# A change to a kernel

A Trainium2 kernel in raw Bass. Each change is traced through the code before it is run; then its result is given, and at the end why.

## The inputs

From the reference program:

~~~python
kernel_name = 'mk_macaron_d1_jaxref_r8_043eac'
_drawn_inputs = setup_inputs
def setup_inputs(seed: int=0):
    np.random.seed(seed)
    _w = jnp.asarray
    def _L0_attn_setup():
        import jax, jax.numpy as jnp
        import numpy as np
        from jax import lax
        N_EMBD = 128
        N_HEAD = 16
        HEAD_DIM = N_EMBD // N_HEAD
        EPS = 1e-06
        B, T = (4, 256)
        def _feature_map(x):
            return jax.nn.elu(x) + 1.0
        key = jax.random.key(seed)
        ks = jax.random.split(key, 5)
        scale = 1.0 / np.sqrt(N_EMBD)
        return {'x': jax.random.normal(ks[0], (B, T, N_EMBD), jnp.float32), 'W_attn': jax.random.normal(ks[1], (N_EMBD, 3 * N_EMBD), jnp.float32) * scale, 'b_attn': jax.random.normal(ks[2], (3 * N_EMBD,), jnp.float32) * 0.01, 'W_proj': jax.random.normal(ks[3], (N_EMBD, N_EMBD), jnp.float32) * scale, 'b_proj': jax.random.normal(ks[4], (N_EMBD,), jnp.float32) * 0.01}
    _L0_attn_in = _L0_attn_setup()
    def _L0_ffn_setup():
        import jax, jax.numpy as jnp
        import numpy as np
        B, S = (4, 64)
        H = 128
        I = 352
        E = 8
        K = 2
        IS = 176
        key = jax.random.key(seed)
        ks = jax.random.split(key, 8)
        def init(k, shape, fan_in):
            return (jax.random.normal(k, shape, jnp.float32) / np.sqrt(fan_in)).astype(jnp.float32)
        return {'hidden_states': jax.random.normal(ks[0], (B, S, H), jnp.float32), 'gate_w': init(ks[1], (H, E), H), 'Wg': init(ks[2], (E, H, I), H), 'Wu': init(ks[3], (E, H, I), H), 'Wd': init(ks[4], (E, I, H), I), 'Sg': init(ks[5], (H, IS), H), 'Su': init(ks[6], (H, IS), H), 'Sd': init(ks[7], (IS, H), IS)}
    _L0_ffn_in = _L0_ffn_setup()
    _d = {'L0_attn_x': _L0_attn_in['x'], 'L0_attn_W_attn': _L0_attn_in['W_attn'], 'L0_attn_b_attn': _L0_attn_in['b_attn'], 'L0_attn_W_proj': _L0_attn_in['W_proj'], 'L0_attn_b_proj': _L0_attn_in['b_proj'], 'L0_ffn_gate_w': _L0_ffn_in['gate_w'], 'L0_ffn_Wg': _L0_ffn_in['Wg'], 'L0_ffn_Wu': _L0_ffn_in['Wu'], 'L0_ffn_Wd': _L0_ffn_in['Wd'], 'L0_ffn_Sg': _L0_ffn_in['Sg'], 'L0_ffn_Su': _L0_ffn_in['Su'], 'L0_ffn_Sd': _L0_ffn_in['Sd']}
    _x0 = _d['L0_attn_x']
    _d['L0_attn_x'] = jax.random.normal(jax.random.fold_in(jax.random.key(seed), 1), (32, 256, 128), dtype=_x0.dtype)
    del _x0
    return _d
def setup_inputs(seed=0):
    import zlib
    import numpy as np
    out = dict(_drawn_inputs(seed))
    spreads = {}
    factors = {'L0_attn_b_attn': 3.526, 'L0_attn_b_proj': 3.795}
    for name, (base, spread) in spreads.items():
        noise = np.random.default_rng([zlib.crc32(name.encode()), seed]).standard_normal(out[name].shape)
        drawn = base * np.exp(spread * noise) if base else spread * noise
        out[name] = jnp.asarray(drawn.astype(out[name].dtype))
    for name, factor in factors.items():
        out[name] = (out[name] * factor).astype(out[name].dtype)
    return out
~~~

## The kernel

This version passes the check below. Parts that the changes do not touch are left out, as marked.

~~~python
import math
from contextlib import ExitStack
import concourse.bass as bass
from concourse import mybir
F32, F16, I32, U32 = mybir.dt.float32, mybir.dt.float16, mybir.dt.int32, mybir.dt.uint32
ALU = mybir.AluOpType
ACT = mybir.ActivationFunctionType
AX = mybir.AxisListType
P = 128
D = 128
E = 8
K = 2
FI = 352
FS = 176
B, S = 32, 256
T = B * S
TILE = P
NJ = 4
GT = NJ * TILE
NG = T // GT
HEADS, HD = 16, 8
BLK = 256
# ... lines 23 to 33 left out
SX, SWT, SH, SBIAS = 10, 8, 2, 10
# ... lines 35 to 39 left out
VD = HD + 1
KW = HEADS * HD
KVW = KW * VD
# ... lines 43 to 48 left out
def macaron(nc, x, w_attn, b_attn, w_proj, b_proj, gate_w, wg, wu, wd, sg, su, sd, out):
    ctx = ExitStack()
    with ctx:
        def sb(name, shape, dt=F32):
            return ctx.enter_context(nc.sbuf_tensor(name, shape, dt))
        def ps(name, shape, dt=F32):
            return ctx.enter_context(nc.psum_tensor(name, shape, dt))
        def sem(name):
            return ctx.enter_context(nc.semaphore(name))
        routed = nc.dram_tensor("routed_rows", (ROWS, WORDS), F32).ap()
        result = nc.dram_tensor("expert_results", (K * T, D), F32).ap()
        X = sb("X", [P, T // P * D])
        PR = sb("PR", [P, NG * NJ * K])
# ... lines 62 to 64 left out
        GW = sb("GW", [P, 2, E], F16)
        SGW = sb("SGW", [P, 2, FS], F16)
        SUW = sb("SUW", [P, 2, FS], F16)
        SDW = sb("SDW", [SW, SC * D])
        AW = sb("AW", [P, 3 * D])
        PW = sb("PW", [P, D])
        WSIZE = E * NC * D
        space = sb("space", [P, 3 * WSIZE])
        expert_w = [space[:, w * WSIZE:(w + 1) * WSIZE] for w in range(3)]
        taken = [0]
        def reused(pattern, **sizes):
            n, at = 1, taken[0]
            for size in sizes.values():
# ... lines 78 to 84 stand in the diff
        bias = sb("bias", [P, 4 * D], F16)
        rows_a = sb("rows_a", [P, P], F16)
        rows_p = sb("rows_p", [P, P], F16)
        ident = sb("ident", [P, P], F16)
        ident32 = sb("ident32", [P, P])
        exp_shift = sb("exp_shift", [P, 1])
        before = sb("before", [P, P], F16)
        ones16 = sb("ones16", [P, P], F16)
        upto = sb("upto", [P, P])
        ones32 = sb("ones32", [P, P])
# ... lines 95 to 108 left out
        xT = [sb(f"xT{u}", [P, 2, GT], F16) for u in range(2)]
# ... lines 110 to 119 left out
        ssil = sb("ssil", [SW, SC, GT])
        hidden = [sb(f"hidden{u}", [SW, SC, GT]) for u in range(2)]
# ... lines 122 to 139 left out
        eh32 = [sb(f"eh32{u}", [P, NC * BLK]) for u in range(2)]
        ehT = [sb(f"ehT{u}", [P, 2, NC, BLK], F16) for u in range(2)]
        ey = [sb(f"ey{u}", [P, HALVES, D]) for u in range(2)]
        places = sb("places", [P, NBLK * HALVES])
        eidx = [sb(f"eidx{u}", [P, HALVES], U32) for u in range(2)]
        carrier = sb("carrier", [P, 2])
        ticket = sb("ticket", [P, ROWS_AHEAD])
        YL = [reused("p (j k d) -> p j k d", j=NJ, k=K, d=D) for u in range(LAST)]
# ... lines 148 to 159 stand in the diff
        def bank(n, m=1):
            return PSUM[:, 512 * n:512 * (n + m)]
        PT = bank(0).bitcast(F16)
        PL = bank(1)
        PG = [bank(3), bank(4)]
# ... lines 165 to 170 stand in the diff
        PE_T = bank(7).bitcast(F16)
        PE_Y = bank(6)
        PTAB = bank(7)
        SUM_BEFORE, SUM_ALL, SUM_UPTO = PTAB[:, 0:P], PTAB[:, P:P + 1], PTAB[:, P + 8:P + 9]
        SUM_OFFSET, SUM_EXPERT = PTAB[:, 256:256 + NBLK], PTAB[:, 384:384 + NBLK]
        s_small_weights, s_first_tokens, s_tokens = sem("s_small_weights"), sem("s_first_tokens"), sem("s_tokens")
        s_filled, s_constants, s_weights_low, s_weights_high = sem("s_filled"), sem("s_constants"), sem("s_weights_low"), sem("s_weights_high")
        s_expert_weights, s_bias_zeroed = [sem(f"s_expert_weights{w}") for w in range(3)], sem("s_bias_zeroed")
        s_phase = sem("s_phase")
        s_gates_high, s_gates_low = sem("s_gates_high"), sem("s_gates_low")
        s_norm_high, s_norm_low, s_norm_turned, s_xT = sem("s_norm_high"), sem("s_norm_low"), sem("s_norm_turned"), sem("s_xT")
        s_logits, s_chosen, s_positions, s_placed_rows = sem("s_logits"), sem("s_chosen"), sem("s_positions"), sem("s_placed_rows")
        s_margin, s_tanh = sem("s_margin"), sem("s_tanh")
        s_shared_gates, s_shared_ups, s_shared_silu, s_shared_hidden, s_shared_out, s_shared_added = (
            sem("s_shared_gates"), sem("s_shared_ups"), sem("s_shared_silu"), sem("s_shared_hidden"), sem("s_shared_out"), sem("s_shared_added"))
        s_scattered = [sem(f"s_scattered{v}") for v in range(ROWS_AHEAD)]
        s_row_words, s_second_tokens = sem("s_row_words"), sem("s_second_tokens")
        s_row_ends, s_padded, s_tables = sem("s_row_ends"), sem("s_padded"), sem("s_tables")
        s_fresh, s_fresh_turned, s_fresh_T, s_fresh_sums = sem("s_fresh"), sem("s_fresh_turned"), sem("s_fresh_T"), sem("s_fresh_sums")
        s_offsets, s_offsets_turned, s_offsets_T, s_block_sums = (
            sem("s_offsets"), sem("s_offsets_turned"), sem("s_offsets_T"), sem("s_block_sums"))
        s_block_rows = [sem(f"s_block_rows{v}") for v in range(XE)]
        s_block_turned, s_block_T, s_block_products, s_block_silu, s_block_hidden, s_block_high, s_block_low, s_block_out, s_block_results, s_block_places = (
            sem("s_block_turned"), sem("s_block_T"), sem("s_block_products"), sem("s_block_silu"), sem("s_block_hidden"), sem("s_block_high"), sem("s_block_low"),
            sem("s_block_out"), sem("s_block_results"), sem("s_block_places"))
        s_carrier = sem("s_carrier")
        s_ticket = sem("s_ticket")
        s_results = [sem("s_results0"), sem("s_results1")]
        s_YL = [sem(f"s_YL{u}") for u in range(LAST)]
        s_combined, s_weighed, s_deviations = sem("s_combined"), sem("s_weighed"), sem("s_deviations")
        s_attn_rows, s_attn_turned, s_xaT = sem("s_attn_rows"), sem("s_attn_turned"), sem("s_xaT")
        s_qkv_products, s_qkv_parts, s_features, s_outer, s_running_sums, s_sums_read = (
# ... lines 203 to 208 stand in the diff
                eng.wait_ge(s, v)
        def phase_end(eng, n):
            eng.drain().then_inc(s_phase, 1)
            eng.wait_ge(s_phase, PHASES * n)
        def pairs(eng, first, last, step, tail=2, head=2):
            for n in range(first, first + head):
                step(n, n % 2)
            with eng.Fori(0, (last - first - head - tail) // 2) as i:
                step(i * 2 + (first + head), 0)
                step(i * 2 + (first + head + 1), 1)
            for n in range(last - tail, last):
                step(n, n % 2)
        def fours(eng, first, last, step):
            for n in range(first, first + XE):
                step(n, n % XE)
            with eng.Fori(0, (last - first - 2 * XE) // XE) as i:
                for v in range(XE):
                    step(i * XE + (first + XE + v), v)
            for n in range(last - XE, last):
# ... lines 228 to 247 left out
        def rest_of(m):
            return {-2: (MERGED, MERGED + 1), -1: (MERGED + 2,), 0: (MERGED + 3,)}.get(m, ()) if isinstance(m, int) else ()
# ... lines 250 to 253 left out
        def weight_parts(w, b):
            if not isinstance(w, int) or w < 2:
# ... lines 256 to 263 left out
        def X3(n):
            return X[:, cols(n, GT)].rearrange("p (j d) -> p j d", j=NJ)
        block = ctx.enter_context(nc.Block())
        @block.sync
        def _(sp):
            def tokens(ap, g):
                return ap[g * GT:(g + 1) * GT, :].rearrange("(j p) d -> p j d", p=P)
# ... lines 271 to 296 left out
            def pads(f):
                wait(sp, s_row_ends, f + 1)
# ... lines 299 to 305 left out
            def load_block(f):
                def step(n, v):
                    if isinstance(n, int) and n == (f + 1) * NBLK - 1:
# ... lines 309 to 312 left out
                    wait(sp, s_block_T, n - (XE - 1))
                    wait(sp, s_block_places, n - (XE - 1))
                    if isinstance(m, int) and m < XE:
# ... lines 316 to 321 left out
            def results(g):
                return result[bass.ds(g * (GT * K), GT * K), :].rearrange("(p j k) d -> p j k d", p=P, k=K)
            def load_last(g, u):
                sp.dma_start(YL[u], results(g)).then_inc(s_YL[u], 16)
            def store(g):
                sp.wait_ge(s_combined, g + (NG + 1))
                sp.dma_start(out[bass.ds(g * GT, GT), :].rearrange("(j p) d -> p j d", p=P), X3(g)).then_inc(s_stored, 16)
            def landed(f, g):
                if not isinstance(g, int):
# ... lines 331 to 334 left out
            def merged(f, g, u):
                landed(f, g)
                load_last(g, u)
                if f and (not isinstance(g, int) or g >= 2):
# ... lines 339 to 384 left out
        def _(pool):
# ... lines 386 to 388 left out
            pool.memset(rows_a[:, :], 0.0)
            pool.memset(rows_p[:, :], 0.0)
            pool.memset(ones32[:, :], 1.0)
            pool.memset(ident[:, :], 0.0)
            pool.memset(ident32[:, :], 0.0)
            pool.memset(exp_shift[:, :], SF * math.log(2.0) - 1.0)
            pool.memset(is_row[:, :], 0.0)
# ... lines 396 to 401 stand in the diff
            pool.memset(rows_a[0:2, :], 2.0 ** (SF - SBIAS))
            pool.memset(rows_p[0:2, :], 2.0 ** -SBIAS)
            pool.drain().then_inc(s_filled, 1)
            pool.affine_select(out=ident[:, :], in_=ident[:, :], compare_op=ALU.not_equal, fill=1.0, base=0,
                               pattern=[[-1, P]], channel_multiplier=1)
            pool.affine_select(out=ident32[:, :], in_=ident32[:, :], compare_op=ALU.not_equal, fill=1.0, base=0,
                               pattern=[[-1, P]], channel_multiplier=1)
            pool.affine_select(out=before[:, :], in_=ones16[:, :], compare_op=ALU.is_gt, fill=0.0, base=0,
                               pattern=[[1, P]], channel_multiplier=-1)
            pool.affine_select(out=upto[:, :], in_=ones32[:, :], compare_op=ALU.is_ge, fill=0.0, base=0,
# ... lines 412 to 417 stand in the diff
                      allow_small_or_imprecise_dtypes=True)
            pool.iota(region0[:, :], [[REGION, E]], base=0, channel_multiplier=0,
                      allow_small_or_imprecise_dtypes=True)
            pool.iota(block_row[:, :], [[BLK, NBLK]], base=0, channel_multiplier=0,
                      allow_small_or_imprecise_dtypes=True)
            for v in range(ROWS_AHEAD):
                pool.iota(row[v][:, :, WORDS - 2], [[K, NJ]], base=(v if v < 3 else v - ROWS_AHEAD) * K * GT, channel_multiplier=K * NJ,
                          allow_small_or_imprecise_dtypes=True)
            pool.drain().then_inc(s_constants, 1)
            def scatter(n, u):
                pool.wait_ge(s_placed_rows, n + 1)
                pool.wait_ge(s_row_words, n + 1)
                pool.tensor_tensor(ticket[:, u:u + 1], ones32[:, 0:1], ones32[:, 0:1], ALU.mult).then_inc(s_ticket, 1)
# ... lines 431 to 434 left out
            def results(n, u):
                if isinstance(n, int) and n in (NBLK - 1, 2 * NBLK - 1):
                    pool.drain().then_inc(s_carrier, 1)
                    return
                pool.wait_ge(s_block_results, n + 1)
                pool.tensor_tensor(carrier[:, u:u + 1], ones32[:, 0:1], ones32[:, 0:1], ALU.mult).then_inc(s_carrier, 1)
                for h in range(HALVES):
                    pool.indirect_dma_start(result, bass.IndirectOffsetOnAxis(ap=eidx[u][:, h:h + 1], axis=0),
                                            ey[u][:, h, :], None, bounds_check=K * T - 1, oob_is_err=False
                                            ).then_inc(s_results[u], 16)
# ... lines 445 to 451 stand in the diff
                pool.wait_ge(s_weighed, g - (MERGED - 1))
                for k in range(K):
                    pool.tensor_tensor(X3(g), X3(g), YL[g % LAST][:, :, k, :], ALU.add)
                    last = pool.drain()
                last.then_inc(s_combined, 1)
            def row_low(n, u):
                pool.wait_ge(s_norm_high, n + 1)
                pool.tensor_tensor(row[u][:, :, D // 2:D].bitcast(F16), xn[:, 0, :, :],
                                   row[u][:, :, 0:D // 2].bitcast(F16), ALU.subtract).then_inc(s_norm_low, 1)
            for f in range(2):
# ... lines 462 to 464 left out
                else:
                    def step(m, u, route, attend, ready, settle):
                        if attend:
                            pool.wait_ge(s_deviations, m + (NG + 3))
                            outer(m + 1, 1, 0)
                        if attend:
# ... lines 471 to 473 left out
                        if ready:
# ... lines 475 to 490 left out
        def _(act):
            def part(dst, src):
                return act.activation(dst, src, ACT.Copy, scale=float(2 ** SWT))
            def expert_weights(w, b):
                if not isinstance(w, int):
# ... lines 496 to 499 left out
                for dst, src in weight_parts(w, b):
                    last = part(dst[0], src)
                last.then_inc(s_weights_high, 1)
            def normalize(dst, slot, g):
                xs = X3(g)
                for j in range(NJ):
                    last = act.activation(dst[:, j, :], xs[:, j, :], ACT.Identity, scale=rstd[:, slot, j:j + 1],
                                          bias=shift[:, slot, j:j + 1])
                return last
            def norm_first(g, v, known):
                act.wait_ge(s_deviations, known)
                wait(act, s_norm_low, g)
                normalize(PXN, v, g)
                act.drain()
            def high_first(g, v):
                wait(act, s_scattered[v], (g - v) * (16 * K * NJ // ROWS_AHEAD))
                act.activation(row[v][:, :, 0:D // 2].bitcast(F16), PXN, ACT.Copy).then_inc(s_norm_high, 1)
# ... lines 517 to 520 left out
            def high(n, u, g):
                act.wait_ge(s_scattered[u], (g - u) * (16 * K * NJ // 2) + 16 * K * NJ * NG // ROWS_AHEAD)
                act.activation(row[u][:, :, 0:D // 2].bitcast(F16), xn[:, 0, :, :], ACT.Copy).then_inc(s_norm_high, 1)
            def evacuate(n, u):
                act.wait_ge(s_norm_turned, n + 1)
                act.activation(xT[u][:, :, :], PT[:, :].rearrange("p (a t) -> p a t", a=2), ACT.Copy).then_inc(s_xT, 1)
# ... lines 527 to 533 left out
            def words(n, v, g, added=None):
# ... lines 535 to 537 left out
                act.activation(row[v][:, :, WORDS - 1], which[:, :, 0], ACT.Copy)
                if added is not None:
                    residual(added)
                if not isinstance(n, int) or n >= ROWS_AHEAD:
                    act.activation(row[v][:, :, WORDS - 2], row[v][:, :, WORDS - 2], ACT.Copy,
                                   bias=float((2 if ffn[0] else ROWS_AHEAD) * K * GT))
                act.drain()
                pr = PR[:, cols(g, NJ * K)].rearrange("p (j k) -> p j k", k=K)
                for k in range(K):
                    last = act.activation(pr[:, :, k], th[:, :], ACT.Copy, scale=0.5 - k, bias=0.5)
                last.then_inc(s_row_words, 1)
            def norm_attention(m):
                act.wait_ge(s_deviations, m + (NG + 1))
                normalize(xn[:, 1, :, :], 1, m).then_inc(s_attn_rows, 1)
            def norm_evacuate(m):
                act.wait_ge(s_attn_turned, m + 1)
                act.activation(xaT[:, :], PT32[:, :], ACT.Copy).then_inc(s_xaT, 1)
            def features(m, q):
# ... lines 556 to 564 stand in the diff
                    for j in range(NJ):
                        y = YL[g % LAST][:, j, k, :]
                        last = act.activation(y, y, ACT.Copy, scale=PR[:, cols(g, NJ * K, j * K + k, 1)])
                last.then_inc(s_weighed, 1)
            def residual(m):
                act.activation(X[:, bass.ds((m + 1) * GT - GT, GT)], POS[1], ACT.Copy).then_inc(s_attention_added, 1)
            def y_evacuate(m):
                act.wait_ge(s_y_turned, m + 1)
                act.activation(yaT[:, :], PT32[:, :], ACT.Copy).then_inc(s_yaT, 1)
# ... lines 574 to 577 left out
            def hi(n, u):
                act.wait_ge(s_block_hidden, n + 1)
                act.activation(ehT[u][:, 0, :, :], eh32[u][:, :].rearrange("p (c t) -> p c t", c=NC), ACT.Copy
                               ).then_inc(s_block_high, 1)
            def results(n, u):
                act.wait_ge(s_block_out, n + 1)
                wait(act, s_results[u], res_value(n, u))
                wait(act, s_carrier, n - 1)
                act.activation(eidx[u][:, :], places[:, cols(n - ffn[0] * NBLK, HALVES)], ACT.Copy)
                act.activation(ey[u][:, :, :], PE_Y[:, 0:BLK].rearrange("p (h d) -> p h d", h=HALVES), ACT.Copy,
# ... lines 588 to 615 left out
            def attention_weights():
                act.activation(bias[:, :], bias_f[:, :], ACT.Copy, scale=2.0 ** SBIAS).then_inc(s_weights_high, 1)
            def first_ffn(n, v, i=None, b=None):
                u = v % 2
                edge = isinstance(n, int)
# ... lines 621 to 643 left out
            def streams(m, u, route, attend, ready, settle):
# ... lines 645 to 650 left out
                if settle:
                    shared_silu(n - 1, 0)
                if ready and not (isinstance(m, int) and m == -2):
                    norm_attention(m + 2)
                if settle:
                    shared_silu(n - 1, 1)
                if route:
                    norm(n, u, m)
# ... lines 659 to 670 stand in the diff
                    weigh(g)
            ffn[0] = 0
            act.wait_ge(s_small_weights, 16 * 11)
            act.wait_ge(s_weights_low, 1)
            o = 0
            for w, n in ((GW, E), (SGW, FS), (SUW, FS)):
                last = part(w[:, 0, :], small_w[:, o:o + n])
                o += n
            last.then_inc(s_gates_high, 1)
# ... lines 680 to 691 left out
        def _(pe):
# ... lines 693 to 696 left out
            def transpose_group(src, s):
                for part in range(2):
                    for j in range(NJ):
                        mm = pe.transpose(PT[:, part * GT + j * P:part * GT + (j + 1) * P], src(part, j), ident[:, :])
                mm.then_inc(s, 1)
            def transposes(n, u, m=None, ready=False):
                pe.wait_ge(s_norm_low, n + 1)
                if m is None:
                    wait(pe, s_xT, n)
                elif ready:
                    pe.wait_ge(s_xaT, m + 3)
# ... lines 708 to 716 stand in the diff
                        mm = pe.matmul(PL[:, j * 2 * E:(j + 1) * 2 * E], xT[u][:, a, t], GW[:, :, :], start=(a == 0), stop=(a == 1))
                mm.then_inc(s_logits, 1)
            def gate_up(n, u, c):
                gates, ups = PS[ffn[0]][c]
                w = slice(c * SW, (c + 1) * SW)
                xh = [xT[u][:, a, :] for a in range(2)]
                if c == 1:
                    pe.wait_ge(s_shared_silu, n * UNITS + 1)
# ... lines 725 to 728 left out
            def gates(n, u):
                wait(pe, s_shared_silu, n * UNITS)
# ... lines 731 to 734 left out
            def ups(n, u):
                wait(pe, s_shared_hidden, n * UNITS)
# ... lines 737 to 740 left out
            def positions(n):
                pe.wait_ge(s_chosen, n + 1)
                pos = PL[:, 64:64 + (NJ + 1) * E]
                ch = chosen[:, :, :].rearrange("p j e -> p (j e)")
                pe.matmul(pos[:, 0:NJ * E], before[:, :], ch, start=True, stop=False, skip_group_check=True)
                for d in range(1, NJ + 1):
                    mm = pe.matmul(pos[:, d * E:(NJ + 1) * E], ones16[:, :], ch[:, 0:(NJ + 1 - d) * E], start=False,
                                   stop=(d == NJ), skip_group_check=True)
                mm.then_inc(s_positions, 1)
# ... lines 750 to 763 left out
            def down(n, u, m=None):
                pe.wait_ge(s_shared_hidden, n * UNITS + UNITS)
                if m is None:
                    wait(pe, s_shared_added, n)
                else:
                    pe.wait_ge(s_attention_added, m + 1)
                for j in range(NJ):
                    t = slice(j * P, (j + 1) * P)
                    for c in range(SC):
                        mm = pe.matmul(POS[ffn[0]][:, j * D:(j + 1) * D], hidden[u][:, c, t], SDW[:, c * D:(c + 1) * D],
                                       start=(c == 0), stop=(c == SC - 1))
                mm.then_inc(s_shared_out, 1)
            def attention_transposes(m):
                pe.wait_ge(s_attn_rows, m + 1)
                if not isinstance(m, int) or m > 1:
                    pe.wait_ge(s_yaT, m - 1)
                else:
                    wait(pe, s_xaT, m)
                for j in range(NJ):
                    mm = pe.transpose(PT32[:, j * P:(j + 1) * P], xn[:, 1, j, :], ident32[:, :])
                mm.then_inc(s_attn_turned, 1)
            def qkv_products(m, q, a):
                j = 2 * q + a
                if q == 0:
                    pe.wait_ge(s_xaT, m + 1)
                    if not isinstance(m, int) or m > 2:
                        pe.wait_ge(s_shared_hidden, (m + (NG - 2)) * UNITS)
                    else:
                        wait(pe, s_qkv_parts, m * 2)
                        wait(pe, s_features, m * 2)
                else:
                    pe.wait_ge(s_qkv_parts, m * 2 + 1)
                    pe.wait_ge(s_features, m * 2 + 1)
                t = slice(j * P, (j + 1) * P)
                pe.matmul(PG[a][:, 0:3 * D], rows_a[:, :], bias[:, 0:3 * D], start=True, stop=False)
                pe.matmul(PG[a][:, 0:3 * D], xaT[:, t], AW[:, :], start=False, stop=True).then_inc(s_qkv_products, 1)
            def running_sums(m, q, a):
# ... lines 801 to 815 stand in the diff
                    pe.wait_ge(s_xT, m + NG)
                else:
                    pe.wait_ge(s_xaT, m + 2)
                for j in range(NJ):
                    mm = pe.transpose(PT32[:, j * P:(j + 1) * P], y32[:, j, :], ident32[:, :])
                mm.then_inc(s_y_turned, 1)
            def project(m):
                if not isinstance(m, int) or m > 1:
                    pe.wait_ge(s_shared_added, m + (NG - 1))
                else:
                    wait(pe, s_attention_added, m)
                pe.matmul(POS[1], rows_p[:, :], bias[:, 3 * D:4 * D].rearrange("p (j d) -> p j d", j=1).to_broadcast([P, NJ, D]),
                          start=True, stop=False)
                pe.matmul(POS[1], ident32[:, :], X[:, cols(m, GT)], start=False, stop=False)
                pe.wait_ge(s_yaT, m + 1)
                for j in range(NJ):
                    t = slice(j * P, (j + 1) * P)
                    mm = pe.matmul(POS[1][:, j * D:(j + 1) * D], yaT[:, t], PW[:, :], start=False, stop=(j == NJ - 1))
                mm.then_inc(s_projected, 1)
            def block_transposes(n, v):
                pe.wait_ge(s_block_rows[v], (n - v) * (16 // XE) + 16)
                wait(pe, s_block_T, n)
                for part in range(2):
                    for h in range(HALVES):
                        at = part * BLK + h * P
                        mm = pe.transpose(PE_T[:, at:at + P],
                                          xe[v][:, h, part * D // 2:(part + 1) * D // 2].bitcast(F16), ident[:, :])
                mm.then_inc(s_block_turned, 1)
# ... lines 844 to 848 left out
            def block_gate_up(n, u, e, ahead=None, v=0):
                pe.wait_ge(s_block_T, n + 1)
                wait(pe, s_block_hidden, n - 1)
                for W, o in ((WG, 0), (WU, NC * BLK)):
                    if o and ahead is not None:
                        read_number(ahead, v)
                    for c in range(NC):
                        w = [W[:, a, bass.ds(e * FP + c * P, P)] for a in range(2)]
                        at = 1536 * u + o + c * BLK
                        mm = product(PSUM[:, at:at + BLK], w, [eT[u][:, 0, :], eT[u][:, 1, :]])
                mm.then_inc(s_block_products, 1)
            def block_down(n, u, e):
                pe.wait_ge(s_block_low, n + 1)
                wait(pe, s_block_results, n)
                for h in range(HALVES):
                    t = slice(h * P, (h + 1) * P)
                    for c in range(NC):
                        w = [WD[:, a, bass.ds(e * (NC * D) + c * D, D)] for a in range(2)]
                        mm = product(PE_Y[:, h * D:(h + 1) * D], [ehT[u][:, 0, c, t], ehT[u][:, 1, c, t]], w,
                                     start=(c == 0), stop=(c == NC - 1))
                mm.then_inc(s_block_out, 1)
# ... lines 870 to 910 left out
            def first_ffn(n, v, i=None, b=None):
                u = v % 2
                edge = isinstance(n, int)
# ... lines 914 to 920 left out
                if not edge or n < NG - 1:
                    logits(n + 1, 1 - u)
# ... lines 923 to 928 left out
            def streams(m, u, route, attend, ready, settle):
                n = m + NG
                if settle:
                    last = isinstance(m, int) and m >= NG - 1
                    if last:
                        pe.wait_ge(s_shared_hidden, (n - 1) * UNITS)
                    else:
                        pe.wait_ge(s_qkv_parts, (m + 1) * 2 + 2)
                        pe.wait_ge(s_features, (m + 1) * 2 + 2)
                    gate_up(n - 1, 1 - u, 0)
                if attend:
                    running_sums(m + 1, 0, 1)
                if settle:
                    gate_up(n - 1, 1 - u, 1)
                if attend:
# ... lines 944 to 956 stand in the diff
                    tables(1)
                if settle:
                    if isinstance(m, int) and m == NG:
                        pe.wait_ge(s_shared_added, n - 1)
                        down(n - 1, 1 - u, m - 1)
# ... lines 962 to 970 stand in the diff
                    project(m + 1)
                if route:
                    positions(n)
            ffn[0] = 0
            transposes(0, 0)
            pe.wait_ge(s_gates_low, 1)
            logits(0, 0)
# ... lines 978 to 987 left out
        def _(dve):
            def low(dst, src, high, scale):
                return dve.scalar_tensor_tensor(out=dst, in0=src, scalar=float(2 ** scale), in1=high,
                                                op0=ALU.mult, op1=ALU.subtract)
# ... lines 992 to 1008 left out
            def deviations(count, first=0, last=2):
                q = slice(first, last)
                v, y, a, h = var[:, q, :], rstd[:, q, :], newton[:, q, :], shift[:, q, :]
                dve.drain()
                dve.tensor_scalar(v, mv[:, q, :, 1], EPS_LN, KAPPA * 2.0 ** (-2 * SX), ALU.add, ALU.mult)
                dve.drain()
                dve.tensor_scalar(y.bitcast(I32), v.bitcast(I32), -0.5, float(0x5f3759df), ALU.mult, ALU.add)
                dve.drain()
                dve.tensor_tensor(a, y, y, ALU.mult)
                dve.drain()
                dve.tensor_tensor(a, a, v, ALU.mult)
                dve.drain()
                dve.scalar_tensor_tensor(out=h, in0=a, scalar=R1, in1=a, op0=ALU.add, op1=ALU.mult)
                dve.drain()
                dve.scalar_tensor_tensor(out=y, in0=h, scalar=R2, in1=y, op0=ALU.add, op1=ALU.mult)
                dve.drain()
                dve.tensor_tensor(a, y, y, ALU.mult)
                dve.drain()
                dve.scalar_tensor_tensor(out=a, in0=a, scalar=-0.5 / KAPPA, in1=v, op0=ALU.mult, op1=ALU.mult)
                dve.drain()
                dve.scalar_tensor_tensor(out=y, in0=a, scalar=1.5, in1=y, op0=ALU.add, op1=ALU.mult)
                dve.drain()
                dve.scalar_tensor_tensor(out=shift[:, q, :], in0=mv[:, q, :, 0], scalar=-1.0, in1=y, op0=ALU.mult,
                                         op1=ALU.mult).then_inc(s_deviations, count)
            def choose(n, u, g):
                wait(dve, s_row_words, n)
                dve.wait_ge(s_logits, n + 1)
                dve.tensor_reduce(lg[:, :, :], PL[:, 0:NJ * 2 * E].rearrange("p (j b e) -> p j e b", j=NJ, b=2), AX.X, ALU.add)
# ... lines 1037 to 1044 left out
                dve.tensor_tensor(pick[:, :, :, :],
                                  expert_no[:, :, :].rearrange("p (k j) e -> p k j e", k=1).to_broadcast([P, K, NJ, E]),
                                  which[:, :, 0:K].rearrange("p j (k e) -> p k j e", e=1).to_broadcast([P, K, NJ, E]),
                                  ALU.is_equal)
                dve.drain()
                dve.tensor_tensor(chosen[:, :, :], pick[:, 0, :, :], pick[:, 1, :, :], ALU.add).then_inc(s_chosen, 1)
            def place(n, u, g):
                dve.wait_ge(s_positions, n + 1)
                pos = PL[:, 64:64 + (NJ + 1) * E].rearrange("p (j e) -> p j e", j=NJ + 1)
                old = counts[:, cols(g, E)]
                bj = old.rearrange("p (j e) -> p j e", j=1).to_broadcast([P, NJ, E])
                dve.tensor_tensor(posb[:, :, :], pos[:, 0:NJ, :], bj, ALU.add)
                dve.drain()
                dve.tensor_tensor(counts[:, cols(g, E, E)], old, pos[:, NJ, :], ALU.add)
                pb = posb[:, :, :].rearrange("p (k j) e -> p k j e", k=1).to_broadcast([P, K, NJ, E])
                dve.tensor_tensor(pk[:, :, :, :], pick[:, :, :, :], pb, ALU.mult)
                dve.drain()
                wait(dve, s_ticket, n - 1)
                dve.tensor_reduce(idx[u][:, :, :], pk[:, :, :, :], AX.X, ALU.max).then_inc(s_placed_rows, 1)
            def shared(n, u, c):
                dve.wait_ge(s_shared_silu, n * UNITS + (c + 1))
                dve.wait_ge(s_shared_ups, n * UNITS + (c + 1))
                if c == 0:
                    wait(dve, s_shared_out, n - 1)
                dve.scalar_tensor_tensor(out=hidden[u][:, c, :], in0=PS[ffn[0]][c][1][0:SW, :], scalar=2.0 ** -(SX + SWT),
                                         in1=ssil[:, c, :], op0=ALU.mult, op1=ALU.mult).then_inc(s_shared_hidden, 1)
            def shared_add(n, g):
                dve.wait_ge(s_shared_out, n + 1)
                xg = X[:, cols(g, GT)]
                dve.scalar_tensor_tensor(out=xg, in0=POS[ffn[0]], scalar=0.5, in1=xg,
                                         op0=ALU.mult, op1=ALU.add).then_inc(s_shared_added, 1)
# ... lines 1076 to 1078 left out
            def tables(f):
                dve.tensor_scalar(nb[:, :], counts[:, :], float(BLK - 1), None, ALU.add)
# ... lines 1081 to 1092 left out
                dve.tensor_scalar(offset[:, NG * E:NG * E + 1], SUM_ALL, -1.0, float(E * REGION // BLK), ALU.mult, ALU.add)
                dve.tensor_tensor(offset[:, 0:NG * E], nb[:, 0:NG * E], SUM_BEFORE, ALU.subtract)
                dve.drain()
                dve.tensor_scalar(past[:, :], block_no[:, :], last_block[:, 0:1], None, ALU.is_ge)
# ... lines 1097 to 1100 left out
                dve.scalar_tensor_tensor(out=rowf[:, :], in0=SUM_OFFSET, scalar=float(BLK), in1=block_row[:, :],
                                         op0=ALU.mult, op1=ALU.add)
# ... lines 1103 to 1107 left out
            def block_mult(n, u):
                dve.wait_ge(s_block_silu, n + 1)
                at = 1536 * u + NC * BLK
                dve.scalar_tensor_tensor(out=eh32[u][:, :], in0=PSUM[:, at:at + NC * BLK], scalar=2.0 ** (SH - SX - SWT),
                                         in1=esil[u][:, :], op0=ALU.mult, op1=ALU.mult).then_inc(s_block_hidden, 1)
# ... lines 1113 to 1115 left out
            def block_place(v, m):
                dve.scalar_tensor_tensor(out=places[:, cols(m, HALVES)], in0=xe[v][:, :, WORDS - 1], scalar=eb[:, bass.ds(m, 1)],
                                         in1=xe[v][:, :, WORDS - 2], op0=ALU.not_equal, op1=ALU.add).then_inc(s_block_places, 1)
# ... lines 1119 to 1162 left out
            def combine_part(f, g, u, j, k):
# ... lines 1164 to 1166 left out
                last = dve.scalar_tensor_tensor(out=x1, in0=YL[u][:, j, k, :], scalar=PR[:, cols(g, NJ * K, j * K + k, 1)],
                                                in1=x1, op0=ALU.mult, op1=ALU.add)
                if j == NJ - 1 and k == K - 1:
                    last.then_inc(s_combined, 1)
            def combine_rest(f, g):
                for k in range(K):
                    for j in range(NJ):
                        combine_part(f, g, g % LAST, j, k)
                    dve.drain()
            def features(m, q):
                dve.wait_ge(s_qkv_parts, m * 2 + (q + 1))
                dve.scalar_tensor_tensor(out=qk[:, q, :, :], in0=expo[:, q, :, :], scalar=2.0 ** SF, in1=PQKV[:, :, 0:2 * D],
                                         op0=ALU.min, op1=ALU.max).then_inc(s_features, 1)
# ... lines 1180 to 1191 stand in the diff
                dve.drain()
                dve.reciprocal(rden[:, :, :], rden[:, :, :])
                dve.drain()
                dve.tensor_tensor(y32[:, :, :].rearrange("p j (h i) -> p j i h", h=HEADS), num[:, :, 1:VD, :],
                                  rden[:, :, :].rearrange("p j (i h) -> p j i h", i=1).to_broadcast([P, NJ, HD, HEADS]),
                                  ALU.mult).then_inc(s_y, 1)
            dve.wait_ge(s_first_tokens, 32)
            def row_low(n, u):
# ... lines 1200 to 1202 left out
            def attention_weights():
# ... lines 1204 to 1206 left out
                dve.tensor_scalar(bias_l[:, :], bias_l[:, :], is_row[:, 1:2], None, ALU.mult)
                dve.drain()
                dve.scalar_tensor_tensor(out=bias[:, :], in0=bias[:, :], scalar=is_row[:, 0:1], in1=bias_l[:, :],
                                         op0=ALU.mult, op1=ALU.add)
# ... lines 1211 to 1213 left out
            def first_ffn(n, v, i=None, b=None):
                u = v % 2
                edge = isinstance(n, int)
# ... lines 1217 to 1258 left out
            for w, n in ((GW, E), (SGW, FS), (SUW, FS)):
                last = low(w[:, 1, :], small_w[:, o:o + n], w[:, 0, :], SWT)
                o += n
            last.then_inc(s_gates_low, 1)
# ... lines 1263 to 1273 left out
            def streams(m, u, route, attending, ready, settle):
                n = m + NG
                end = isinstance(m, int) and m == NG
# ... lines 1277 to 1279 left out
                if (route or ready) and not (isinstance(m, int) and m == -2):
                    deviations(1)
                if settle:
                    shared(n - 1, 1 - u, 0)
                if attending:
                    attend(m + 1, 0, 1)
                if settle:
                    shared(n - 1, 1 - u, 1)
                if settle:
# ... lines 1289 to 1294 stand in the diff
                if ready:
                    features(m + 2, 0)
                if ready and not (isinstance(m, int) and m == NG - 3):
                    if not isinstance(m, int) or m > 0:
                        dve.wait_ge(s_combined, NG)
                    moments(1, m + 3)
# ... lines 1301 to 1306 stand in the diff
                if settle:
                    shared_add(n - 1, m - 1)
                if route:
                    choose(n, u, m)
                if ready:
                    attend(m + 2, 0, 0)
            ffn[0] = 1
            for u in range(2):
                dve.tensor_scalar(row[u][:, :, WORDS - 2], row[u][:, :, WORDS - 2], float(-K * (T - 2 * GT)), None, ALU.add)
# ... lines 1316 to 1340 left out
~~~

## The check

Each version is built for the chip and then run in the instruction-level simulator with its race detector on. The run must end, and the outputs must be finite and agree with the reference within bounds. A version can fail by a data race, a semaphore race, a deadlock, NaN or inf, wrong values, a read of memory that it has not written, or a refusal by the build. The simulator fills memory that was never written with NaN and refuses most reads of bytes that still belong to an earlier tile. The race detector takes semaphore waits and drains, with what follows from them, as order. Queue order serves between TensorE's matmuls and transposes, except in the row-tile case below; on another engine it does not order a compute instruction's write after an earlier compute instruction's read, whatever the distance. It also counts as data races, when nothing orders them, two engines on one PSUM bank and 32-partition quadrant, reads included; two matmuls from different row tiles of one tiling mode into one bank and quadrant; and two Pool instructions in which different Q7 cores both read or both write the same 16 partitions, the cores being counted from each operand's start partition. A wait on an engine's compute instruction covers its earlier compute instructions. Most reads of SBUF or PSUM bytes last written under another tensor's name are refused, padding included.

## Change 1, to the kernel above

~~~diff
--- before.py
+++ after.py
@@ -78,7 +78,7 @@
                 n *= size
             taken[0] += n
             return space[:, at:at + n].rearrange(pattern, **sizes)
-        prod = sb("prod", [P, 2, KVW])
+        prod = sb("prod", [P, 2, HEADS * VD * (HD + 1)])
         small_w = prod[:, :, :].rearrange("p a w -> p (a w)")
         bias_f = sb("bias_f", [P, 4 * D])
         bias_l = sb("bias_l", [P, 4 * D], F16)
@@ -148,12 +148,15 @@
         xaT = sb("xaT", [P, GT])
         expo = sb("expo", [P, 2, 2, 2 * D])
         qk = sb("qk", [P, 2, 2, 2 * D])
-        val = sb("val", [P, 2, 2, HD, HEADS])
+        val = sb("val", [P, 2, 2, VD, HEADS])
+        same_head = sb("same_head", [P, VD, HEADS])
+        total = sb("total", [P, 2, VD, HEADS])
+        qT = sb("qT", [P, 2, P])
         kv = reused("p (q a w) -> p q a w", q=2, a=2, w=KW * HD)
         num = sb("num", [P, NJ, VD, HEADS])
         rden = sb("rden", [P, NJ, HEADS])
         y32 = reused("p (j d) -> p j d", j=NJ, d=D)
-        yaT = sb("yaT", [P, GT])
+        yaT = reused("p (t a) -> p t a", t=GT, a=1)[:, :, 0]
         is_row = sb("is_row", [P, 2])
         ffn = [0]
         PSUM = ps("PSUM", [P, 8 * 512])
@@ -165,6 +168,8 @@
         PS = [[(bank(2), bank(4)), (bank(3), bank(5))], [(bank(3), bank(4)), (bank(3), bank(4))]]
         PQKV = bank(3, 2).rearrange("p (a c) -> p a c", a=2)
         PT32 = bank(0)
+        TOTAL, QT = PL[:, 112:112 + VD * HEADS], PL[:, 256:256 + P]
+        CARRY = PL[:, 112:112 + VD * HEADS]
         PXN = bank(7).rearrange("p (j d) -> p j d", j=NJ)
         POS = [bank(6), bank(2)]
         PKV = bank(5, 3)[:, 3 * 512 - KVW:3 * 512]
@@ -203,6 +208,8 @@
             sem("s_qkv_products"), sem("s_qkv_parts"), sem("s_features"), sem("s_outer"), sem("s_running_sums"), sem("s_sums_read"))
         s_y, s_y_turned, s_yaT, s_projected, s_attention_added = (
             sem("s_y"), sem("s_y_turned"), sem("s_yaT"), sem("s_projected"), sem("s_attention_added"))
+        s_total_products, s_total, s_qT, s_carry, s_carried = (
+            sem("s_total_products"), sem("s_total"), sem("s_qT"), sem("s_carry"), sem("s_carried"))
         s_stored = sem("s_stored")
         def wait(eng, s, v):
             if not isinstance(v, int) or v > 0:
@@ -396,6 +403,8 @@
             pool.memset(pad_rows[:, :, :], 0.0)
             pool.memset(exp_i[:, NBLK:NBLK + 2], 0)
             pool.memset(expert_step[:, :], 1.0)
+            pool.memset(same_head[:, :, :], 1.0)
+            pool.memset(val[:, :, :, :, :], 1.0)
             pool.drain()
             pool.memset(expert_step[:, 0:(NG - 1) * E].rearrange("p (g e) -> p g e", e=E)[:, :, E - 1:E], float(1 - E))
             pool.memset(pad_rows[:, :, WORDS - 2:WORDS - 1], NOTOK)
@@ -412,6 +421,11 @@
                                pattern=[[1, P]], channel_multiplier=-1)
             pool.affine_select(out=is_row[:, :], in_=is_row[:, :], compare_op=ALU.not_equal, fill=1.0, base=0,
                                pattern=[[-1, 2]], channel_multiplier=1)
+            pool.affine_select(out=same_head[:, :, :], in_=same_head[:, :, :], compare_op=ALU.is_ge, fill=0.0, base=0,
+                               pattern=[[0, VD], [-HD, HEADS]], channel_multiplier=1)
+            pool.drain()
+            pool.affine_select(out=same_head[:, :, :], in_=same_head[:, :, :], compare_op=ALU.is_ge, fill=0.0, base=HD - 1,
+                               pattern=[[0, VD], [HD, HEADS]], channel_multiplier=-1)
             pool.iota(expert_no[:, :, :], [[0, NJ], [1, E]], base=0, channel_multiplier=0,
                       allow_small_or_imprecise_dtypes=True)
             pool.iota(block_no[:, :], [[1, NBLK]], base=0, channel_multiplier=0,
@@ -445,7 +459,7 @@
             def outer(m, q, a):
                 pool.wait_ge(s_features, m * 2 + (q + 1))
                 k4 = qk[:, q, a, D:2 * D].rearrange("p (j h i) -> p j h i", j=1, h=HEADS).to_broadcast([P, HD, HEADS, HD])
-                v4 = val[:, q, a, :, :].rearrange("p j (h i) -> p j h i", i=1).to_broadcast([P, HD, HEADS, HD])
+                v4 = val[:, q, a, 1:VD, :].rearrange("p j (h i) -> p j h i", i=1).to_broadcast([P, HD, HEADS, HD])
                 pool.tensor_tensor(kv[:, q, a, :].rearrange("p (j h i) -> p j h i", j=HD, h=HEADS), k4, v4, ALU.mult
                                    ).then_inc(s_outer, 1)
             def combine(g):
@@ -556,9 +570,15 @@
                 act.wait_ge(s_qkv_products, m * NJ + (2 * q + 2))
                 act.activation(expo[:, q, :, :], PQKV[:, :, 0:2 * D], ACT.Exp, scale=2.0 ** -SF, bias=exp_shift[:, :])
                 for a in range(2):
-                    last = act.activation(val[:, q, a, :, :], PG[a][:, 2 * D:3 * D].rearrange("p (h j) -> p j h", h=HEADS),
+                    last = act.activation(val[:, q, a, 1:VD, :], PG[a][:, 2 * D:3 * D].rearrange("p (h j) -> p j h", h=HEADS),
                                           ACT.Copy, scale=2.0 ** -SF)
                 last.then_inc(s_qkv_parts, 1)
+            def turned_q(m, q):
+                act.wait_ge(s_total_products, 2 * m + (q + 1))
+                act.activation(qT[:, q, :], QT, ACT.Copy).then_inc(s_qT, 1)
+            def carry(m, q):
+                act.wait_ge(s_carry, 2 * m + (q + 1))
+                act.activation(prod[:, 1, :].rearrange("p (v i) -> p v i", i=HD + 1)[:, :, HD], CARRY, ACT.Copy).then_inc(s_carried, 1)
             def weigh(g):
                 act.wait_ge(s_YL[g % LAST], (g // LAST + 1) * 16)
                 for k in range(K):
@@ -659,12 +679,18 @@
                     high(n, u, m)
                 if ready and not (isinstance(m, int) and m == -2):
                     norm_evacuate(m + 2)
+                if attend:
+                    turned_q(m + 1, 1)
                 if ready:
                     features(m + 2, 0)
+                if attend:
+                    carry(m + 1, 1)
                 if route:
                     evacuate(n, u)
                 if ready:
+                    turned_q(m + 2, 0)
                     features(m + 2, 1)
+                    carry(m + 2, 0)
                 if attend:
                     y_evacuate(m + 1)
                 for g in rest_of(m):
@@ -708,9 +734,10 @@
                 else:
                     pe.wait_ge(s_yaT, m + 1)
                 transpose_group(lambda part, j: row[u][:, j, part * D // 2:(part + 1) * D // 2].bitcast(F16), s_norm_turned)
-            def logits(n, u):
+            def logits(n, u, carried=0):
                 pe.wait_ge(s_xT, n + 1)
                 wait(pe, s_placed_rows, n)
+                wait(pe, s_carried, carried)
                 for j in range(NJ):
                     t = slice(j * P, (j + 1) * P)
                     for a in range(2):
@@ -801,15 +828,22 @@
                 j = 2 * q + a
                 pe.wait_ge(s_outer, m * NJ + (j + 1))
                 wait(pe, s_sums_read, m * NJ + j)
-                pe.matmul(PKV[:, 0:KW], upto[:, :], qk[:, q, a, D:2 * D], start=True, stop=(a == 0))
-                if a:
-                    pe.matmul(PKV[:, 0:KW], ones32[:, :], qk[:, q, 0, D:2 * D], start=False, stop=True)
+                pe.matmul(PKV[:, 0:KW], upto[:, :], qk[:, q, a, D:2 * D], start=True, stop=True)
                 for lo in (0, 512):
-                    sums = PKV[:, KW + lo:KW + lo + 512]
-                    mm = pe.matmul(sums, upto[:, :], kv[:, q, a, lo:lo + 512], start=True, stop=(a == 0))
-                    if a:
-                        mm = pe.matmul(sums, ones32[:, :], kv[:, q, 0, lo:lo + 512], start=False, stop=True)
+                    mm = pe.matmul(PKV[:, KW + lo:KW + lo + 512], upto[:, :], kv[:, q, a, lo:lo + 512], start=True, stop=True)
                 mm.then_inc(s_running_sums, 1)
+            def total_products(m, q):
+                if q:
+                    pe.wait_ge(s_placed_rows, m + (NG - 1))
+                else:
+                    wait(pe, s_carried, 2 * m)
+                    pe.wait_ge(s_features, 2 * m + 1)
+                pe.matmul(TOTAL, qk[:, q, 0, D:2 * D], val[:, q, 0, :, :].rearrange("p v h -> p (v h)"), start=True, stop=True)
+                pe.transpose(QT, qk[:, q, 1, 0:D], ident32[:, :]).then_inc(s_total_products, 1)
+            def carry(m, q):
+                pe.wait_ge(s_total, 2 * m + (q + 1))
+                pe.wait_ge(s_qT, 2 * m + (q + 1))
+                pe.matmul(CARRY, qT[:, q, :], total[:, q, :, :].rearrange("p v h -> p (v h)"), start=True, stop=True).then_inc(s_carry, 1)
             def y_transposes(m, route):
                 pe.wait_ge(s_y, m + 1)
                 if route:
@@ -944,13 +978,18 @@
                     running_sums(m + 1, 1, 0)
                 if ready and not (isinstance(m, int) and m == -2):
                     attention_transposes(m + 2)
+                if attend:
+                    total_products(m + 1, 1)
+                if ready and not (isinstance(m, int) and m == -2):
                     for a in range(2):
                         qkv_products(m + 2, 0, a)
                 if attend:
                     running_sums(m + 1, 1, 1)
+                    carry(m + 1, 1)
                 if route:
                     transposes(n, u, m, ready)
                 if ready:
+                    total_products(m + 2, 0)
                     for a in range(2):
                         qkv_products(m + 2, 1, a)
                 if isinstance(m, int) and m == NG:
@@ -962,9 +1001,10 @@
                     else:
                         down(n - 1, 1 - u, m)
                 if ready:
+                    carry(m + 2, 0)
                     running_sums(m + 2, 0, 0)
                 if route:
-                    logits(n, u)
+                    logits(n, u, 2 * m + 5 if ready else 2 * m + 4 if attend else 0)
                 if attend:
                     y_transposes(m + 1, route)
                 if attend:
@@ -1180,12 +1220,18 @@
             def attend(m, q, a):
                 j = 2 * q + a
                 dve.wait_ge(s_running_sums, m * NJ + (j + 1))
-                q3 = qk[:, q, a, 0:D].rearrange("p (v c) -> p v c", v=1).to_broadcast([P, VD, KW])
-                dve.tensor_tensor(prod[:, a, :].rearrange("p (v c) -> p v c", v=VD),
-                                  PKV[:, :].rearrange("p (v c) -> p v c", v=VD), q3, ALU.mult).then_inc(s_sums_read, 1)
-                dve.drain()
-                dve.tensor_reduce(num[:, j, :, :], prod[:, a, :].rearrange("p (v h i) -> p v h i", v=VD, h=HEADS),
-                                  AX.X, ALU.add)
+                q3 = qk[:, q, a, 0:D].rearrange("p (v h i) -> p v h i", v=1, h=HEADS).to_broadcast([P, VD, HEADS, HD])
+                pr = prod[:, a, 0:KVW + a * VD * HEADS].rearrange("p (v h i) -> p v h i", v=VD, h=HEADS)
+                dve.tensor_tensor(pr[:, :, :, 0:HD], PKV[:, :].rearrange("p (v h i) -> p v h i", v=VD, h=HEADS), q3, ALU.mult
+                                  ).then_inc(s_sums_read, 1)
+                dve.drain()
+                if a:
+                    dve.wait_ge(s_carried, 2 * m + (q + 1))
+                dve.tensor_reduce(num[:, j, :, :], pr, AX.X, ALU.add)
+            def mask_total(m, q):
+                dve.wait_ge(s_total_products, 2 * m + (q + 1))
+                dve.tensor_tensor(total[:, q, :, :], TOTAL.rearrange("p (v h) -> p v h", v=VD), same_head[:, :, :], ALU.mult
+                                  ).then_inc(s_total, 1)
             def divide(m):
                 dve.drain()
                 dve.tensor_scalar(rden[:, :, :], num[:, :, 0, :], EPS_DEN * 4.0 ** SF, None, ALU.add)
@@ -1289,6 +1335,7 @@
                     place(n - 1, 1 - u, m - 1)
                 if attending:
                     attend(m + 1, 1, 0)
+                    mask_total(m + 1, 1)
                 if settle and end:
                     ends()
                     tables(1)
@@ -1301,6 +1348,7 @@
                 if attending:
                     attend(m + 1, 1, 1)
                 if ready:
+                    mask_total(m + 2, 0)
                     features(m + 2, 1)
                 if attending:
                     divide(m + 1)
~~~

### Trace

1. Inventory of the hunks.
- `prod` widens to 2 x 1296 floats; `small_w` is a view of it.
- `val` gets a ninth plane. `same_head`, `total` and `qT` are new, and `yaT` moves into `space`.
- `TOTAL`, `CARRY` (PL columns 112..255) and `QT` (256..383) are put in bank 1.
- Five semaphores are new.
- Pool: memsets of `same_head` and `val`, two selects, and `outer` reads planes 1..8.
- ACT: `turned_q` and `carry`. PE: a wait in `logits`, `running_sums` without the `ones32` products, `total_products` and `carry`. DVE: `attend` with a ninth column, and `mask_total`.

2. Shapes. VD*HEADS = 144, so TOTAL ends at 256 and QT at 384, both inside bank 1. Logits use 0..63 and positions use 64..103. No columns overlap except TOTAL with CARRY, which is intended. `pr` for a=0 has 1152 elements, viewed as 9x16x8. For a=1 it has 1296, viewed as 9x16x9. ACT writes column HD through "(v i)" with i=9, giving 144 elements. These match.

3. Algebra. TOTAL[c, (v,h)] is the sum over tokens t of k[t,c]*val[t,v,h], with plane 0 equal to 1 from the Pool memset. The mask keeps c in 8h..8h+7: the first select keeps c-8h>=0 and the second keeps 7+8h-c>=0. The carry is q(a=1) times that, summed over c, which equals the removed `ones32` contribution for a=0. The value is right.

4. Who writes `val` before PE reads it? Plane 0 comes from Pool before `s_filled`/`s_constants`. Planes 1..8 come from ACT before `s_qkv_parts`. For q=0 PE waits `s_features` 2m+1, which DVE raises after its wait on `s_qkv_parts`. For q=1, `running_sums(m+1, 1, 0)` just before has waited on `s_outer`, which follows `s_features`. That read is ordered.

5. Does ACT's write into `prod[:, 1, ...]` race with an earlier DVE reduce? `carry` on ACT waits `s_carry`, which needs `s_total` from `mask_total`. `mask_total(m+1, 1)` is issued after `attend(m+1, 0, 1)`, and `mask_total(m+2, 0)` after `attend(m+1, 1, 1)`. A wait on the DVE instruction covers its earlier ones, so the reduce is done. The product writes only columns 0..7. The next reduce waits `s_carried`. This closes.

6. Can the waits form a cycle? Take a middle trip, m=5.
- PE issues `total_products(6,1)`, `qkv_products(7,0,*)`, `running_sums(6,1,1)`, then `carry(6,1)`.
- ACT runs `turned_q(6,1)`, `features(7,0)`, then `carry(6,1)`.
- DVE runs `attend(6,1,0)`, `mask_total(6,1)`, `features(7,0)`, then `attend(6,1,1)`, which needs `s_carried` 14.
- PE's `carry` needs `s_total` 14 and `s_qT` 14, both produced earlier on those queues.

For q=0 PE `carry(7,0)` needs `mask_total(7,0)`, after `attend(6,1,1)`, and `turned_q(7,0)`. Neither waits on a later PE item. Then `logits` waits 2*5+5 = 15, which is `carry(7,0)`. Counts agree: (6,1) gives 14 and (7,0) gives 15. No cycle appears in the printed lines.

7. Bank 1, PE writes against readers.
- `total_products(m+1, 1)` waits `s_placed_rows` m+NG, so `place(n-1)` has finished reading PL.
- `total_products(m+2, 0)` waits `s_carried` 2(m+2), so ACT's read of the q=1 carry is done.
- `logits` waits `s_carried` too.
- In trip m=-1 there was no `logits` after `carry(0,0)`. PE `attention_transposes(1)` waits `s_attn_rows` 2, which ACT raises after its earlier `carry(0,0)`, so that one is ordered as well.
- PE `carry` waits for both readers through `s_total` and `s_qT`.

8. Bank 1, reader against reader. `pe.transpose(QT, ...).then_inc(s_total_products, 1)` releases two engines.
- ACT: `act.wait_ge(s_total_products, 2 * m + (q + 1))`, then `act.activation(qT[:, q, :], QT, ACT.Copy)`.
- DVE: `dve.wait_ge(s_total_products, 2 * m + (q + 1))`, then `tensor_tensor(total..., TOTAL..., same_head...)`.

Both read PL, bank 1, on all 128 partitions. The Trainium skill's PSUM page says two engines on one bank and quadrant collide at different columns too, ScalarE read with VectorE read included. Is one made to wait for the other? `s_qT` is awaited only by PE's `carry`, and `s_total` only by the same `carry`.

9. Could another chain order the pair? Take m=-2, where (0,0) first runs.
- ACT: `features(0,0)`, `turned_q(0,0)`, `features(0,1)`.
- DVE: `features(0,0)` gives `s_features` 1, then `mask_total(0,0)` directly, then `features(0,1)`.

The DVE wait on `s_qkv_parts` 2, which would come after `turned_q`, stands after `mask_total`. ACT's `turned_q` waits nothing from DVE later than `s_features` 1, via PE. Between the two DVE items the printed diff context holds only `attend(m+1,1,1)` when attending and left-out lines for moments. Those lines precede `features(m+2, 1)` and belong to the combined/moments part. The pair is unordered.

10. The q=1 pair, m=5. DVE reaches `mask_total(6,1)` after `attend(6,1,0)`, which waits `s_running_sums` 27, raised before `total_products(6,1)`. ACT reaches `turned_q(6,1)` after `norm_evacuate(7)`, which PE's transposes issued before `total_products` release. Again the sole gate for both is `s_total_products` 14. DVE's next wait on ACT, `s_qkv_parts` in `features(7,0)`, comes afterwards. The same overlap recurs every trip.

11. Remaining places. `yaT` in `space` is written by ACT before PE's `project`. Whether the load of expert weights into `space` is over by then lies in left-out load lines. Pool `outer`'s v4 view keeps four dimensions. The two in-place selects of `same_head` have a drain between them. PE `carry`'s start=True in bank 1 falls outside any open accumulation group.

12. Weighing. Values, counts and ordering of writes hold up. What stays open is the ACT copy of QT against the DVE masking of TOTAL, both in bank 1 and both released by one increment, on every use from the first. The check counts reads of one bank by two engines as a race. The forecast is a data race at `turned_q` against `mask_total`. The `yaT` placement is a lesser, unseen risk of the same kind.

Verdict before the run: it fails with a data race (chance of passing: 8 in 100).

### Result

The version failed with a data race.

~~~text
PsumBankConflict: PSUM bank conflict (core 0): Activation READ(PSUM) and the earlier DVE READ(PSUM) both use PSUM bank 1, partitions 0-31, and nothing orders them: the earlier instruction is DVE instruction #954 and engine Activation is only synchronized with DVE instructions through #945.
Prior Instruction I-12154 : DVE TensorTensor wait:S[s_total_products]>=1 out=[dt.float32@total_set:[[288, 128], [1, 144]]] in=[dt.float32@PSUM_set+624:[[4096, 128], [1, 144]], dt.float32@same_head_set:[[144, 128], [1, 144]]] op=AluOpType.mult  update:S[s_total]++1
Current Instruction I-3733 : ACT Activation wait:S[s_total_products]>=1 out=[dt.float32@qT_set:[[256, 128], [1, 128]]] in=[dt.float32@PSUM_set+768:[[4096, 128], [1, 128]], 0, 1, 0] func=ActivationFunctionType.Copy  update:S[s_qT]++1
~~~

## Trying a fix

Step 8 of the trace found this fault, and steps 9 and 10 the missing order. DVE #954 is `mask_total(0, 0)` reading TOTAL at +624; the Activation is `turned_q(0, 0)` reading QT at +768, both in bank 1. Activation knows DVE only through #945. One reader must wait for the other.

~~~diff
--- before.py
+++ after.py
@@ -575,5 +575,5 @@
                 last.then_inc(s_qkv_parts, 1)
             def turned_q(m, q):
-                act.wait_ge(s_total_products, 2 * m + (q + 1))
+                act.wait_ge(s_total, 2 * m + (q + 1))
                 act.activation(qT[:, q, :], QT, ACT.Copy).then_inc(s_qT, 1)
             def carry(m, q):
~~~

`s_total` follows DVE's read and its wait on `s_total_products`, so one wait orders ACT after both DVE and PE. Counts match: 2m+1, then 2m+2. DVE reaches `mask_total(m+2, 0)` through `attend(m+1, 1, 1)`, whose `s_carried` comes from ACT's `carry(m+1, 1)`, earlier than `turned_q(m+2, 0)`; no cycle shows. Left-out lines of `moments` and the reuse of `space` by `yaT` against the expert weights are the remaining risks. Chance of passing: 77 in 100.

The patched version passed the check.

The run confirms that waiting on `s_total` orders the two reads without a deadlock; the patched version was not run on a chip. The patch cures the fault. It gives up the overlap of the QT copy with the masking, and ACT's later work in the trip now also waits for `mask_total`. The change's algorithm stays whole, and the one wait covers both q=0 and q=1. The forecast's doubts about `moments` and `yaT` rested on left-out lines; the check found nothing there.

## Why change 1 failed

The deciding rule is one engine at a time on a PSUM bank and 32-partition quadrant, reads included. It comes from the check's terms and from the Trainium skill's PSUM page, which reports `PSUM_COLLISION` (status 1004) and mostly wrong data for such readers when the reads overlap. Before the change, the only printed reads of `PL` were DVE's, in `choose` and `place`. This kernel on a chip: not run.

The trace in hindsight. The forecast before the first run was right. Step 8 decided it, by naming both reads and their single shared gate, and step 10 holds for the q=1 pair.

One phrase in step 9 is false: `mask_total(0,0)` "directly" after `features(0,0)`. At m=-2 the printed call `moments(1, m + 3)` stands between them. It adds no order with `turned_q` in the printed lines, and its body is left out.

The `yaT` doubt of step 11 rested on left-out load lines. The patched version keeps that placement and passes, so the check has no objection to it. Its pass also supports steps 3, 5, 6 and 7, though no run tested those hunks alone.

To carry over. When a change lets two engines access PSUM with no order between them, as when one TensorE increment releases both, check whether their operands share a bank and quadrant. If they do, waits and drains, with what follows from them, must order the two, a single engine must make both accesses (with a wait or an explicit drain between them if one writes bytes that the other touches), or one operand must move to another bank or quadrant. This holds even when both only read and the columns are disjoint.
